# Tile context built with linearize=True for the two-phase filtered-resampling and spectral-gate attention kernel

A Trainium2 kernel in Tile, reviewed for correctness before it was run.

## The reference

~~~python
import numpy as np
import jax
import jax.numpy as jnp
def _softmax(x, axis=-1):
    return jax.nn.softmax(x, axis=axis)
def _gelu(x):
    return jax.nn.gelu(x, approximate=True)
def _silu(x):
    return jax.nn.silu(x)
def _sigmoid(x):
    return jax.nn.sigmoid(x)
def _layernorm(x, axis=-1, eps=1e-5):
    m = jnp.mean(x, axis=axis, keepdims=True)
    v = jnp.var(x, axis=axis, keepdims=True)
    return (x - m) / jnp.sqrt(v + eps)
def _scatter_add(tgt, idx, src, axis=0):
    return tgt.at[idx].add(src)
def _segment_sum(src, seg, n):
    return jax.ops.segment_sum(src, seg, n)
kernel_name = 'mk_conv_seq_d2_conv_nchw64_d1e6c0'
def setup_inputs(seed: int = 0):
    np.random.seed(seed)
    _w = jnp.asarray
    def _rec_inputs():
        import jax
        import jax.numpy as jnp
        _gk = jax.random.key(seed)
        x = 0.000266 + 1 * jax.random.normal(jax.random.fold_in(_gk, 1), (16, 64, 128, 128), jnp.float32)
        return x
    x = _rec_inputs()
    def _L0_conv_setup():
        import jax, jax.numpy as jnp
        import numpy as np
        L = 1
        U = 2
        Q = 0.5
        NUMTAPS = 7
        KAISER_BETA = 6.0
        def make_kaiser_filter(fc, numtaps, beta=KAISER_BETA):
            m = np.arange(numtaps) - (numtaps - 1) / 2.0
            h = 2.0 * fc * np.sinc(2.0 * fc * m) * np.kaiser(numtaps, beta)
            h = h / h.sum()
            return h.astype(np.float32)
        def upfirdn2d(x, f, up=1, down=1, padding=0, gain=1.0):
            B, C, H, W = x.shape
            if up > 1:
                x = x.reshape(B, C, H, 1, W, 1)
                x = jnp.pad(x, ((0, 0), (0, 0), (0, 0), (0, up - 1), (0, 0), (0, up - 1)))
                x = x.reshape(B, C, H * up, W * up)
            p = int(padding)
            if p > 0:
                x = jnp.pad(x, ((0, 0), (0, 0), (p, p), (p, p)))
            fk = (f * jnp.asarray(gain, x.dtype) ** 0.5)[::-1].astype(x.dtype)
            k = fk.shape[0]
            Hc, Wc = (x.shape[2], x.shape[3])
            xf = x.reshape(B * C, 1, Hc, Wc)
            xf = jax.lax.conv_general_dilated(xf, fk.reshape(1, 1, 1, k), (1, 1), 'VALID')
            xf = jax.lax.conv_general_dilated(xf, fk.reshape(1, 1, k, 1), (1, 1), 'VALID')
            x = xf.reshape(B, C, xf.shape[2], xf.shape[3])
            if down > 1:
                x = x[:, :, ::down, ::down]
            return x
        key = jax.random.key(seed)
        x = jax.random.normal(key, (16, 64, 128, 128), dtype=jnp.float32)
        fc = 1.0 / (2.0 * L * U)
        lpf = jnp.asarray(make_kaiser_filter(fc, NUMTAPS))
        return {'x': x, 'lpf': lpf}
    _L0_conv_all = _L0_conv_setup()
    _L0_conv_in = {k: v for k, v in _L0_conv_all.items() if k in ('lpf', )}
    del _L0_conv_all
    def _L1_conv_setup():
        import jax, jax.numpy as jnp
        import numpy as np
        from jax import lax
        B, C, H, W = (4, 64, 128, 128)
        NUM_HEADS = 4
        D = C // NUM_HEADS
        SR1, SR2 = (8, 16)
        RED = 4
        EPS = 1e-05
        def _layernorm(x, gamma, beta):
            mu = jnp.mean(x, axis=-1, keepdims=True)
            var = jnp.var(x, axis=-1, keepdims=True)
            return (x - mu) * lax.rsqrt(var + EPS) * gamma + beta
        def _conv(x, w, stride, pad='VALID', groups=1):
            return lax.conv_general_dilated(x, w, (stride, stride), pad, dimension_numbers=('NCHW', 'OIHW', 'NCHW'), feature_group_count=groups)
        def _forward(x, fg_w1, fg_w2, q_w, q_b, sr1_w, sr1_b, ln1_g, ln1_b, kv1_w, kv1_b, sr2_w, sr2_b, ln2_g, ln2_b, kv2_w, kv2_b, dw_w, proj_w, proj_b):
            b, c, h, w = x.shape
            n = h * w
            spec = jnp.fft.rfft2(x, norm='ortho')
            mag = jnp.abs(spec)
            hid = jax.nn.gelu(jnp.einsum('bchw,oc->bohw', mag, fg_w1), approximate=False)
            gate = jax.nn.sigmoid(jnp.einsum('bchw,oc->bohw', hid, fg_w2))
            x_gated = jnp.fft.irfft2(spec * gate, s=(h, w), norm='ortho')
            xf = x + x_gated
            x_flat = xf.reshape(b, c, n).transpose(0, 2, 1)
            q = (x_flat @ q_w + q_b).reshape(b, n, NUM_HEADS, D).transpose(0, 2, 1, 3)
            def kv_path(sr_w, sr_b, ln_g, ln_b, kv_w, kv_b, stride):
                xs = _conv(xf, sr_w, stride) + sr_b[None, :, None, None]
                _, _, hs, ws = xs.shape
                xs_flat = _layernorm(xs.reshape(b, c, hs * ws).transpose(0, 2, 1), ln_g, ln_b)
                kv = xs_flat @ kv_w + kv_b
                k, v = (kv[..., :c], kv[..., c:])
                v_sp = v.transpose(0, 2, 1).reshape(b, c, hs, ws)
                v_sp = _conv(v_sp, dw_w, 1, pad=((1, 1), (1, 1)), groups=c)
                v = v_sp.reshape(b, c, hs * ws).transpose(0, 2, 1)
                return (k, v)
            k1, v1 = kv_path(sr1_w, sr1_b, ln1_g, ln1_b, kv1_w, kv1_b, SR1)
            k2, v2 = kv_path(sr2_w, sr2_b, ln2_g, ln2_b, kv2_w, kv2_b, SR2)
            k = jnp.concatenate([k1, k2], axis=1)
            v = jnp.concatenate([v1, v2], axis=1)
            nk = k.shape[1]
            k = k.reshape(b, nk, NUM_HEADS, D).transpose(0, 2, 1, 3)
            v = v.reshape(b, nk, NUM_HEADS, D).transpose(0, 2, 1, 3)
            scale = D ** (-0.5)
            attn = jax.nn.softmax(jnp.einsum('bhqd,bhkd->bhqk', q, k) * scale, axis=-1)
            out = jnp.einsum('bhqk,bhkd->bhqd', attn, v)
            out = out.transpose(0, 2, 1, 3).reshape(b, n, c)
            out = out @ proj_w + proj_b
            return out.transpose(0, 2, 1).reshape(b, c, h, w) + x
        key = jax.random.key(seed)
        ks = jax.random.split(key, 20)
        g = lambda i, shape, s=0.02: jax.random.normal(ks[i], shape, dtype=jnp.float32) * s
        inp = {'x': jax.random.normal(ks[0], (B, C, H, W), dtype=jnp.float32), 'fg_w1': g(1, (C // RED, C)), 'fg_w2': g(2, (C, C // RED)), 'q_w': g(3, (C, C)), 'q_b': g(4, (C,)), 'sr1_w': g(5, (C, C, SR1, SR1)), 'sr1_b': g(6, (C,)), 'ln1_g': 1.0 + g(7, (C,), 0.1), 'ln1_b': g(8, (C,), 0.1), 'kv1_w': g(9, (C, 2 * C)), 'kv1_b': g(10, (2 * C,)), 'sr2_w': g(11, (C, C, SR2, SR2)), 'sr2_b': g(12, (C,)), 'ln2_g': 1.0 + g(13, (C,), 0.1), 'ln2_b': g(14, (C,), 0.1), 'kv2_w': g(15, (C, 2 * C)), 'kv2_b': g(16, (2 * C,)), 'dw_w': g(17, (C, 1, 3, 3)), 'proj_w': g(18, (C, C)), 'proj_b': g(19, (C,))}
        return inp
    _L1_conv_all = _L1_conv_setup()
    _L1_conv_in = {k: v for k, v in _L1_conv_all.items() if k in ('fg_w1', 'fg_w2', 'q_w', 'q_b', 'sr1_w', 'sr1_b', 'ln1_g', 'ln1_b', 'kv1_w', 'kv1_b', 'sr2_w', 'sr2_b', 'ln2_g', 'ln2_b', 'kv2_w', 'kv2_b', 'dw_w', 'proj_w', 'proj_b', )}
    del _L1_conv_all
    return {
        "x": x,
        "L0_conv_lpf": _L0_conv_in["lpf"],
        "L1_conv_fg_w1": _L1_conv_in["fg_w1"],
        "L1_conv_fg_w2": _L1_conv_in["fg_w2"],
        "L1_conv_q_w": _L1_conv_in["q_w"],
        "L1_conv_q_b": _L1_conv_in["q_b"],
        "L1_conv_sr1_w": _L1_conv_in["sr1_w"],
        "L1_conv_sr1_b": _L1_conv_in["sr1_b"],
        "L1_conv_ln1_g": _L1_conv_in["ln1_g"],
        "L1_conv_ln1_b": _L1_conv_in["ln1_b"],
        "L1_conv_kv1_w": _L1_conv_in["kv1_w"],
        "L1_conv_kv1_b": _L1_conv_in["kv1_b"],
        "L1_conv_sr2_w": _L1_conv_in["sr2_w"],
        "L1_conv_sr2_b": _L1_conv_in["sr2_b"],
        "L1_conv_ln2_g": _L1_conv_in["ln2_g"],
        "L1_conv_ln2_b": _L1_conv_in["ln2_b"],
        "L1_conv_kv2_w": _L1_conv_in["kv2_w"],
        "L1_conv_kv2_b": _L1_conv_in["kv2_b"],
        "L1_conv_dw_w": _L1_conv_in["dw_w"],
        "L1_conv_proj_w": _L1_conv_in["proj_w"],
        "L1_conv_proj_b": _L1_conv_in["proj_b"],
    }
def reference(x, L0_conv_lpf, L1_conv_fg_w1, L1_conv_fg_w2, L1_conv_q_w, L1_conv_q_b, L1_conv_sr1_w, L1_conv_sr1_b, L1_conv_ln1_g, L1_conv_ln1_b, L1_conv_kv1_w, L1_conv_kv1_b, L1_conv_sr2_w, L1_conv_sr2_b, L1_conv_ln2_g, L1_conv_ln2_b, L1_conv_kv2_w, L1_conv_kv2_b, L1_conv_dw_w, L1_conv_proj_w, L1_conv_proj_b):
    import jax
    import jax.numpy as jnp
    def _L0_conv_ref(x, lpf):
        import jax, jax.numpy as jnp
        import numpy as np
        L = 1
        U = 2
        Q = 0.5
        NUMTAPS = 7
        KAISER_BETA = 6.0
        def make_kaiser_filter(fc, numtaps, beta=KAISER_BETA):
            m = np.arange(numtaps) - (numtaps - 1) / 2.0
            h = 2.0 * fc * np.sinc(2.0 * fc * m) * np.kaiser(numtaps, beta)
            h = h / h.sum()
            return h.astype(np.float32)
        def upfirdn2d(x, f, up=1, down=1, padding=0, gain=1.0):
            B, C, H, W = x.shape
            if up > 1:
                x = x.reshape(B, C, H, 1, W, 1)
                x = jnp.pad(x, ((0, 0), (0, 0), (0, 0), (0, up - 1), (0, 0), (0, up - 1)))
                x = x.reshape(B, C, H * up, W * up)
            p = int(padding)
            if p > 0:
                x = jnp.pad(x, ((0, 0), (0, 0), (p, p), (p, p)))
            fk = (f * jnp.asarray(gain, x.dtype) ** 0.5)[::-1].astype(x.dtype)
            k = fk.shape[0]
            Hc, Wc = (x.shape[2], x.shape[3])
            xf = x.reshape(B * C, 1, Hc, Wc)
            xf = jax.lax.conv_general_dilated(xf, fk.reshape(1, 1, 1, k), (1, 1), 'VALID')
            xf = jax.lax.conv_general_dilated(xf, fk.reshape(1, 1, k, 1), (1, 1), 'VALID')
            x = xf.reshape(B, C, xf.shape[2], xf.shape[3])
            if down > 1:
                x = x[:, :, ::down, ::down]
            return x
        B, C, H, W = x.shape
        q_in = jnp.quantile(x.reshape(B, C, -1), Q, axis=-1)
        x = x + jax.nn.relu(-q_in)[:, :, None, None]
        padding = lpf.shape[0] - 1
        y = upfirdn2d(x, lpf, up=U, padding=padding, gain=float(U) ** 2)
        y = jnp.maximum(y, 0.0)
        y = upfirdn2d(y, lpf, down=U, padding=0, gain=1.0)
        return y
    def _L1_conv_ref(x, fg_w1, fg_w2, q_w, q_b, sr1_w, sr1_b, ln1_g, ln1_b, kv1_w, kv1_b, sr2_w, sr2_b, ln2_g, ln2_b, kv2_w, kv2_b, dw_w, proj_w, proj_b):
        import jax, jax.numpy as jnp
        import numpy as np
        from jax import lax
        B, C, H, W = (4, 64, 128, 128)
        NUM_HEADS = 4
        D = C // NUM_HEADS
        SR1, SR2 = (8, 16)
        RED = 4
        EPS = 1e-05
        def _layernorm(x, gamma, beta):
            mu = jnp.mean(x, axis=-1, keepdims=True)
            var = jnp.var(x, axis=-1, keepdims=True)
            return (x - mu) * lax.rsqrt(var + EPS) * gamma + beta
        def _conv(x, w, stride, pad='VALID', groups=1):
            return lax.conv_general_dilated(x, w, (stride, stride), pad, dimension_numbers=('NCHW', 'OIHW', 'NCHW'), feature_group_count=groups)
        def _forward(x, fg_w1, fg_w2, q_w, q_b, sr1_w, sr1_b, ln1_g, ln1_b, kv1_w, kv1_b, sr2_w, sr2_b, ln2_g, ln2_b, kv2_w, kv2_b, dw_w, proj_w, proj_b):
            b, c, h, w = x.shape
            n = h * w
            spec = jnp.fft.rfft2(x, norm='ortho')
            mag = jnp.abs(spec)
            hid = jax.nn.gelu(jnp.einsum('bchw,oc->bohw', mag, fg_w1), approximate=False)
            gate = jax.nn.sigmoid(jnp.einsum('bchw,oc->bohw', hid, fg_w2))
            x_gated = jnp.fft.irfft2(spec * gate, s=(h, w), norm='ortho')
            xf = x + x_gated
            x_flat = xf.reshape(b, c, n).transpose(0, 2, 1)
            q = (x_flat @ q_w + q_b).reshape(b, n, NUM_HEADS, D).transpose(0, 2, 1, 3)
            def kv_path(sr_w, sr_b, ln_g, ln_b, kv_w, kv_b, stride):
                xs = _conv(xf, sr_w, stride) + sr_b[None, :, None, None]
                _, _, hs, ws = xs.shape
                xs_flat = _layernorm(xs.reshape(b, c, hs * ws).transpose(0, 2, 1), ln_g, ln_b)
                kv = xs_flat @ kv_w + kv_b
                k, v = (kv[..., :c], kv[..., c:])
                v_sp = v.transpose(0, 2, 1).reshape(b, c, hs, ws)
                v_sp = _conv(v_sp, dw_w, 1, pad=((1, 1), (1, 1)), groups=c)
                v = v_sp.reshape(b, c, hs * ws).transpose(0, 2, 1)
                return (k, v)
            k1, v1 = kv_path(sr1_w, sr1_b, ln1_g, ln1_b, kv1_w, kv1_b, SR1)
            k2, v2 = kv_path(sr2_w, sr2_b, ln2_g, ln2_b, kv2_w, kv2_b, SR2)
            k = jnp.concatenate([k1, k2], axis=1)
            v = jnp.concatenate([v1, v2], axis=1)
            nk = k.shape[1]
            k = k.reshape(b, nk, NUM_HEADS, D).transpose(0, 2, 1, 3)
            v = v.reshape(b, nk, NUM_HEADS, D).transpose(0, 2, 1, 3)
            scale = D ** (-0.5)
            attn = jax.nn.softmax(jnp.einsum('bhqd,bhkd->bhqk', q, k) * scale, axis=-1)
            out = jnp.einsum('bhqk,bhkd->bhqd', attn, v)
            out = out.transpose(0, 2, 1, 3).reshape(b, n, c)
            out = out @ proj_w + proj_b
            return out.transpose(0, 2, 1).reshape(b, c, h, w) + x
        return _forward(x, fg_w1, fg_w2, q_w, q_b, sr1_w, sr1_b, ln1_g, ln1_b, kv1_w, kv1_b, sr2_w, sr2_b, ln2_g, ln2_b, kv2_w, kv2_b, dw_w, proj_w, proj_b)
    def _gn(v, G=32, eps=1e-5):
        B_, C_, H_, W_ = v.shape
        g = v.reshape(B_, G, C_ // G, H_, W_)
        m = jnp.mean(g, axis=(2, 3, 4), keepdims=True)
        s = jnp.var(g, axis=(2, 3, 4), keepdims=True)
        return ((g - m) / jnp.sqrt(s + eps)).reshape(v.shape)
    def _ln_c(v, eps=1e-6):
        m = jnp.mean(v, axis=1, keepdims=True)
        s = jnp.var(v, axis=1, keepdims=True)
        return (v - m) / jnp.sqrt(s + eps)
    def _ln_t(v, eps=1e-5):
        m = jnp.mean(v, axis=-1, keepdims=True)
        s = jnp.var(v, axis=-1, keepdims=True)
        return (v - m) / jnp.sqrt(s + eps)
    def _to_tokens(v):
        B_, C_, H_, W_ = v.shape
        return v.reshape(B_, C_, H_ * W_).transpose(0, 2, 1)
    def _from_tokens(t, like):
        B_, C_, H_, W_ = like.shape
        return t.transpose(0, 2, 1).reshape(B_, C_, H_, W_)
    x = _L0_conv_ref(x, L0_conv_lpf)
    x = _L1_conv_ref(x, L1_conv_fg_w1, L1_conv_fg_w2, L1_conv_q_w, L1_conv_q_b, L1_conv_sr1_w, L1_conv_sr1_b, L1_conv_ln1_g, L1_conv_ln1_b, L1_conv_kv1_w, L1_conv_kv1_b, L1_conv_sr2_w, L1_conv_sr2_b, L1_conv_ln2_g, L1_conv_ln2_b, L1_conv_kv2_w, L1_conv_kv2_b, L1_conv_dw_w, L1_conv_proj_w, L1_conv_proj_b)
    return x
_drawn_inputs = setup_inputs
def setup_inputs(seed=0):
    import zlib
    import numpy as np
    out = dict(_drawn_inputs(seed))
    spreads = {}
    factors = {'L1_conv_fg_w1': 8.0,
     'L1_conv_fg_w2': 8.0,
     'L1_conv_q_w': 8.0,
     'L1_conv_q_b': 8.0,
     'L1_conv_sr1_w': 8.0,
     'L1_conv_sr1_b': 8.0,
     'L1_conv_ln1_g': 8.0,
     'L1_conv_ln1_b': 8.0,
     'L1_conv_kv1_w': 8.0,
     'L1_conv_kv1_b': 8.0,
     'L1_conv_sr2_w': 8.0,
     'L1_conv_sr2_b': 35.538,
     'L1_conv_ln2_g': 8.0,
     'L1_conv_ln2_b': 8.0,
     'L1_conv_kv2_w': 8.0,
     'L1_conv_kv2_b': 24.511,
     'L1_conv_dw_w': 8.0,
     'L1_conv_proj_w': 8.0,
     'L1_conv_proj_b': 8.0}
    for name, (base, spread) in spreads.items():
        noise = np.random.default_rng([zlib.crc32(name.encode()), seed]).standard_normal(out[name].shape)
        drawn = base * np.exp(spread * noise) if base else spread * noise
        out[name] = jnp.asarray(drawn.astype(out[name].dtype))
    for name, factor in factors.items():
        out[name] = (out[name] * factor).astype(out[name].dtype)
    return out
~~~

## The kernel before

This version passed the check below.

~~~python
from contextlib import ExitStack
import numpy as np
import concourse.bass as bass
import concourse.tile as tile
from concourse import mybir
from concourse._compat import with_exitstack
F32 = mybir.dt.float32
I32 = mybir.dt.int32
U8 = mybir.dt.uint8
AF = mybir.ActivationFunctionType
ALU = mybir.AluOpType
AX = mybir.AxisListType
PSUM = bass.MemoryType.PSUM
DRAM = bass.MemoryType.DRAM
B, C, H, W = 16, 64, 128, 128
NPIX = H * W
HALF = NPIX // 2
NH, D = 4, 16
RED = 16
NK1, NK2 = 256, 64
NK = NK1 + NK2
OUT0 = (0, 43, 85)
UPN = 91
UPT = 3 * UPN
WING = 127
SIDE = 61
MID0, MIDN, MIDU = 61, 6, 17
KY = 65
RANK = (NPIX - 1) // 2
BIG = 3.0e38
_CST = [
    ("ident", 128), ("nident", 128), ("pair", 128), ("swap", 128), ("ones", 128),
    ("fh", 128), ("fwc", 128), ("fws", 128), ("fwn", 128),
    ("iv1", 256), ("iv2", 256), ("ihc", 128), ("ihs", 128),
]
_W1 = [
    ("ut", UPT), ("uw", WING), ("um", 32), ("dw", 2 * 64), ("dm", 4 * MIDN), ("dtp", 3 * 128), ("w1", 32), ("w2", 128),
]
_W2 = [
    ("k1", 128), ("k2", 128), ("v1", 64), ("v2", 64), ("q", 128), ("proj", 64), ("lng1", 1), ("lnb1", 1),
    ("lng2", 1), ("lnb2", 1), ("kb1", 1), ("vb1", 1), ("kb2", 1), ("vb2", 1), ("qb", 1), ("projb", 1), ("dw", 9),
    ("srb1", 1), ("srb2", 1),
]
def _cols(spec):
    at, o = {}, 0
    for n, w in spec:
        at[n] = slice(o, o + w)
        o += w
    return at, o
CST_AT, CST_N = _cols(_CST)
W1_AT, W1_N = _cols(_W1)
W2_AT, W2_N = _cols(_W2)
def _constants():
    c = np.zeros((128, CST_N), np.float64)
    i = np.arange(128)
    c[:, CST_AT["ident"]] = np.eye(128)
    c[:, CST_AT["nident"]] = -np.eye(128)
    c[:, CST_AT["pair"]] = (i[:, None] % 64) == (i[None, :] % 64)
    c[:, CST_AT["swap"]] = i[None, :] == (i[:, None] + 64) % 128
    c[:, CST_AT["ones"]] = 1.0
    turn = (i[:, None] * i[None, :]) % 128
    cos = np.cos(2 * np.pi * turn / 128)
    sin = np.sin(2 * np.pi * turn / 128)
    cos[turn % 64 == 32] = 0.0
    sin[turn % 64 == 0] = 0.0
    c[:, CST_AT["fh"]] = np.concatenate([cos[:, :65], -sin[:, 1:64]], 1)
    c[:, CST_AT["fwc"]] = cos / 128
    c[:, CST_AT["fws"]] = sin / 128
    c[:, CST_AT["fwn"]] = -sin / 128
    c[:, CST_AT["iv1"]] = np.concatenate([cos, sin], 1)
    c[:, CST_AT["iv2"]] = np.concatenate([-sin, cos], 1)
    fold = np.where((i == 0) | (i == 64), 1.0, 2.0)[:, None] / 128
    ihc, ihs = fold * cos, -fold * sin
    ihs[0] = ihc[64]
    c[:, CST_AT["ihc"]] = np.concatenate([ihc[:64], ihc[:64]])
    c[:, CST_AT["ihs"]] = np.concatenate([ihs[:64], ihs[:64]])
    vinit = np.zeros((128, 384), np.float32)
    for h in range(NH):
        for j in range(2):
            vinit[:, 128 * j + 32 * h + 16 : 128 * j + 32 * h + 32] = 1.0
        r, at = 64 * (h % 2), 256 + 64 * (h // 2) + 32 * (h % 2)
        vinit[r : r + 64, at + 16 : at + 32] = 1.0
    return c.astype(np.float32), vinit
@with_exitstack
def spectral_gate_attention(ctx: ExitStack, tc: tile.TileContext, x, cst, vinit, w1, w2, sr1, sr2, out):
    nc = tc.nc
    const = ctx.enter_context(tc.tile_pool(name="const", bufs=1))
    dram = ctx.enter_context(tc.tile_pool(name="dram", bufs=1, space=DRAM))
    csb = const.tile([128, CST_N], F32, name="csb")
    nc.sync.dma_start(out=csb, in_=cst)
    def cs(name, rows=128):
        return csb[0:rows, CST_AT[name]]
    ident = cs("ident")
    zd = [dram.tile([C, H, W], F32, name=f"zd{b}") for b in range(B)]
    xfd = [dram.tile([C, H, W], F32, name=f"xfd{b}") for b in range(B)]
    phase1(tc, nc, cs, ident, x, w1, zd, xfd)
    phase2(tc, nc, cs, ident, vinit, w2, sr1, sr2, zd, xfd, out)
@with_exitstack
def phase1(ctx, tc, nc, cs, ident, x, w1, zd, xfd):
    G = 4
    NG = C // G
    wp = ctx.enter_context(tc.tile_pool(name="p1w", bufs=1))
    big = ctx.enter_context(tc.tile_pool(name="p1big", bufs=1))
    small = ctx.enter_context(tc.tile_pool(name="p1small", bufs=2))
    st = ctx.enter_context(tc.tile_pool(name="p1s", bufs=22))
    work = ctx.enter_context(tc.tile_pool(name="p1work", bufs=2))
    io = ctx.enter_context(tc.tile_pool(name="p1io", bufs=3))
    ps2 = ctx.enter_context(tc.tile_pool(name="p1ps2", bufs=3, space=PSUM))
    ps1 = ctx.enter_context(tc.tile_pool(name="p1ps1", bufs=2, space=PSUM))
    w1s = wp.tile([128, W1_N], F32, name="w1s")
    nc.sync.dma_start(out=w1s, in_=w1)
    ut = w1s[:, W1_AT["ut"]]
    uw = w1s[:, W1_AT["uw"]]
    um = w1s[:, W1_AT["um"]]
    dw = w1s[:, W1_AT["dw"]].rearrange("p (k n) -> p k n", k=2)
    dm = w1s[:, W1_AT["dm"]]
    dtp = w1s[:, W1_AT["dtp"]].rearrange("p (j n) -> p j n", j=3)
    w1b = w1s[:, W1_AT["w1"]]
    w2b = w1s[:, W1_AT["w2"]]
    def bank(name):
        return ps1.tile([128, 512], F32, name=name, tag="b1")
    def banks(name):
        return ps2.tile([128, 2, 512], F32, name=name, tag="b2")
    shifts = {}
    def tofloat(key, name):
        m = small.tile([128, 1], I32, name=f"m{name}", tag="mm")
        nc.vector.tensor_scalar(m, key, 31, 0x7FFFFFFF, ALU.arith_shift_right, ALU.bitwise_and)
        f = small.tile([128, 1], I32, name=f"f{name}", tag="mf", bufs=3)
        nc.vector.tensor_tensor(f, key, m, ALU.bitwise_xor)
        return f.bitcast(F32)
    def median(b):
        xm = big.tile([128, HALF], F32, name=f"xm{b}", tag="xm")
        xv = x[b].rearrange("c (f h) w -> f c (h w)", f=2)
        for f in range(2):
            nc.sync.dma_start(out=xm[64 * f : 64 * f + 64, :], in_=xv[f])
        hit = big.tile([128, HALF], U8, name=f"hit{b}", tag="hit")
        key = small.tile([128, 1], I32, name=f"key{b}", tag="key")
        nc.vector.memset(key, -(1 << 31))
        yield
        for bit in range(31, -1, -1):
            n = f"{b}_{bit}"
            step = (1 << bit) - (1 << 32 if bit == 31 else 0)
            cand = small.tile([128, 1], I32, name=f"cand{n}", tag="cand")
            nc.vector.tensor_scalar(cand, key, step, None, ALU.bitwise_xor)
            thr = tofloat(cand, n)
            cnt = small.tile([128, 1], F32, name=f"cnt{n}", tag="cnt")
            nc.vector.tensor_scalar(hit, xm, thr, None, ALU.is_lt, ALU.add, accum_out=cnt)
            tot = bank(f"tot{n}")
            nc.tensor.matmul(tot[:, 0:1], cs("pair"), cnt, start=True, stop=True)
            keep = small.tile([128, 1], I32, name=f"keep{n}", tag="keep")
            nc.vector.tensor_scalar(keep, tot[:, 0:1], float(RANK), None, ALU.is_le)
            nc.vector.copy_predicated(key, keep, cand)
            yield
        low = tofloat(key, f"{b}_low")
        cnt = small.tile([128, 1], F32, name=f"above{b}", tag="cnt")
        nc.vector.tensor_scalar(hit, xm, low, None, ALU.is_gt, ALU.add, accum_out=cnt)
        tot = bank(f"atot{b}")
        nc.tensor.matmul(tot[:, 0:1], cs("pair"), cnt, start=True, stop=True)
        same = small.tile([128, 1], I32, name=f"same{b}", tag="keep")
        nc.vector.tensor_scalar(same, tot[:, 0:1], float(NPIX - RANK - 2), None, ALU.is_le)
        NS = 16
        L = HALF // NS
        least = small.tile([128, NS], F32, name=f"least{b}", tag="least")
        for s in range(NS):
            cut = slice(s * L, (s + 1) * L)
            up = work.tile([128, L], F32, name=f"up{b}_{s}", tag="up")
            nc.gpsimd.memset(up, BIG)
            nc.vector.copy_predicated(up, hit[:, cut], xm[:, cut])
            nc.vector.tensor_reduce(least[:, s : s + 1], up, AX.X, ALU.min)
        high = small.tile([128, 1], F32, name=f"high{b}", tag="high")
        nc.vector.tensor_reduce(high, least, AX.X, ALU.min)
        other = bank(f"oth{b}")
        nc.tensor.matmul(other[:, 0:1], cs("swap"), high, start=True, stop=True)
        nc.vector.tensor_tensor(high, high, other[:, 0:1], ALU.min)
        nc.vector.copy_predicated(high, same, low)
        hh = small.tile([128, 1], F32, name=f"hh{b}", tag="hh")
        nc.vector.tensor_scalar(hh, high, 0.5, None, ALU.mult)
        q = small.tile([128, 1], F32, name=f"q{b}", tag="q")
        nc.vector.scalar_tensor_tensor(q, low, 0.5, hh, ALU.mult, ALU.add)
        s = small.tile([128, 1], F32, name=f"s{b}", tag="s")
        nc.vector.tensor_scalar(s, q, -1.0, 0.0, ALU.mult, ALU.max)
        diag = small.tile([64, 64], F32, name=f"diag{b}", tag="diag")
        nc.vector.tensor_scalar(diag, ident[0:64, 0:64], s[0:64], None, ALU.mult)
        row = bank(f"row{b}")
        nc.tensor.matmul(row[:, 0:64], cs("ones", 64), diag, start=True, stop=True)
        sb = small.tile([128, 64], F32, name=f"sb{b}", tag="sb")
        nc.vector.tensor_copy(sb, row[:, 0:64])
        shifts[b] = sb
        yield
    x4s, a_s, r_s, t4s, zs, fs, specs = {}, {}, {}, {}, {}, {}, {}
    def load(b, g):
        c0 = G * g
        x4 = io.tile([128, G, W], F32, name=f"x4{b}_{g}", tag="x4")
        nc.sync.dma_start(out=x4, in_=x[b, c0 : c0 + G].rearrange("c h w -> h c w"))
        nc.gpsimd.tensor_tensor(
            x4, x4, shifts[b][:, c0 : c0 + G].unsqueeze(2).to_broadcast([128, G, W]), ALU.add
        )
        x4s[b, g] = x4
    def up_rows(b, g, p):
        n = f"{b}_{g}{p}"
        a_ps = banks(f"aps{n}")
        for i in range(2):
            nc.tensor.matmul(a_ps[:, i, 0:UPT], x4s[b, g][:, 2 * p + i, :], ut, start=True, stop=True)
        a = work.tile([128, 2, UPT], F32, name=f"a{n}", tag="a", bufs=3)
        nc.scalar.copy(a, a_ps[:, :, 0:UPT])
        a_s[b, g, p] = a
    def up_cols(b, g, p):
        n = f"{b}_{g}{p}"
        a = a_s[b, g, p]
        r = work.tile([WING, 2, 2, UPT], F32, name=f"r{n}", tag="r")
        for i in range(2):
            r_ps = banks(f"rps{n}{i}")
            for k in range(2):
                half = slice(64 * k, 64 * k + 64)
                nc.tensor.matmul(r_ps[0:WING, k, 0:UPT], uw[half], a[half, i, :], start=True, stop=True)
            nc.scalar.activation(r[:, i], r_ps[0:WING, :, 0:UPT], AF.Relu, scale=4.0)
        r_s[b, g, p] = r
        if p == 0:
            return
        m_ps = bank(f"mps{n}")
        for q in range(2):
            a = a_s.pop((b, g, q))
            for i in range(2):
                s = 32 * (2 * q + i)
                nc.tensor.matmul(m_ps[s : s + 32, 0:UPT], um, a[:, i, :], start=True, stop=True)
        rm = work.tile([128, UPT], F32, name=f"rm{n}", tag="rm")
        nc.scalar.activation(rm, m_ps[:, 0:UPT], AF.Relu, scale=4.0)
        r_s[b, g] = rm
    def down_cols(b, g, p):
        n = f"{b}_{g}{p}"
        r = r_s.pop((b, g, p))
        if p == 0:
            t4s[b, g] = work.tile([UPN, 3, G, W], F32, name=f"t4{n}", tag="t4")
        t4 = t4s[b, g]
        t_ps = banks(f"tps{n}")
        for i in range(2):
            for j in range(3):
                for k in range(2):
                    at = 128 * j + 64 * k
                    nc.tensor.matmul(
                        t_ps[0:UPN, i, at : at + 64],
                        r[:, i, k, UPN * j : UPN * j + UPN],
                        dw[0:WING, k, :],
                        start=True,
                        stop=True,
                    )
        if p == 1:
            rm = r_s.pop((b, g))
            for j in range(3):
                nc.tensor.matmul(
                    t_ps[0:UPN, 0, 384 + 24 * j : 408 + 24 * j],
                    rm[:, UPN * j : UPN * j + UPN],
                    dm,
                    start=True,
                    stop=True,
                )
        for i in range(2):
            nc.scalar.copy(
                t4[:, :, 2 * p + i, :], t_ps[0:UPN, i, 0:384].rearrange("p (j w) -> p j w", j=3)
            )
        if p == 1:
            for j in range(3):
                nc.scalar.copy(
                    t4[:, j, :, MID0 : MID0 + MIDN],
                    t_ps[0:UPN, 0, 384 + 24 * j : 408 + 24 * j].rearrange("p (g w) -> p g w", g=G),
                )
    def down_rows(b, g):
        n = f"{b}_{g}"
        c0 = G * g
        t4 = t4s.pop((b, g))
        z_ps = bank(f"zps{n}")
        for j in range(3):
            nc.tensor.matmul(
                z_ps, dtp[0:UPN, j, :], t4[:, j].rearrange("p g w -> p (g w)"), start=(j == 0), stop=(j == 2)
            )
        z = io.tile([128, G, W], F32, name=f"z{n}", tag="z")
        nc.scalar.copy(z, z_ps.rearrange("p (g w) -> p g w", g=G))
        nc.gpsimd.dma_start(out=zd[b][c0 : c0 + G].rearrange("c h w -> h c w"), in_=z)
        zs[b, g] = z
    def fourier_rows(b, g):
        n = f"{b}_{g}"
        z = zs.pop((b, g))
        f_ps = bank(f"fps{n}")
        for i in range(G):
            nc.tensor.matmul(f_ps[:, 128 * i : 128 * i + 128], z[:, i, :], cs("fh"), start=True, stop=True)
        f = work.tile([128, G, 128], F32, name=f"f{n}", tag="f")
        nc.scalar.copy(f, f_ps.rearrange("p (g k) -> p g k", g=G))
        fs[b, g] = f
    def fourier_cols(b, g):
        n = f"{b}_{g}"
        f = fs.pop((b, g))
        s_ps = banks(f"sps{n}")
        sv = s_ps[:, :, 0 : G * KY].rearrange("p r (g k) -> p r g k", g=G)
        re, im = f[:, :, 0:KY], f[:, :, KY:128]
        nc.tensor.matmul(sv[:, 0], cs("fwc"), re, start=True, stop=False)
        nc.tensor.matmul(sv[:, 0, :, 1:64], cs("fws"), im, start=False, stop=True)
        nc.tensor.matmul(sv[:, 1], cs("fwn"), re, start=True, stop=False)
        nc.tensor.matmul(sv[:, 1, :, 1:64], cs("fwc"), im, start=False, stop=True)
        s = st.tile([128, 2, G, KY], F32, name=f"sp{n}", tag="sp")
        nc.scalar.copy(s, sv)
        specs[b, g] = s
    gates = {}
    def gate(b):
        mag = big.tile([128, KY, C], F32, name=f"mag{b}", tag="mag")
        for g in range(NG):
            q1 = work.tile([128, G, KY], F32, name=f"q1{b}_{g}", tag="q1")
            nc.scalar.activation(q1, specs[b, g][:, 0], AF.Square)
            q2 = work.tile([128, G, KY], F32, name=f"q2{b}_{g}", tag="q2")
            nc.gpsimd.tensor_tensor(q2, specs[b, g][:, 1], specs[b, g][:, 1], ALU.mult)
            nc.gpsimd.tensor_tensor(q1, q1, q2, ALU.add)
            nc.scalar.activation(mag[:, :, G * g : G * g + G].rearrange("p k g -> p g k"), q1, AF.Sqrt)
            if g % 8 == 7:
                yield
        hid = big.tile([128, 2, 512], F32, name=f"hid{b}", tag="hid")
        for r in range(2):
            h_ps = bank(f"hps{b}_{r}")
            for q in range(4):
                t_ps = bank(f"mt{b}_{r}{q}")
                for i in range(4):
                    k = 2 * (16 * r + 4 * q + i)
                    nc.tensor.transpose(
                        t_ps[:, 128 * i : 128 * i + 128], mag[:, k : k + 2, :].rearrange("p k c -> p (k c)"), ident
                    )
                mt = work.tile([128, 512], F32, name=f"mts{b}_{r}{q}", tag="mt")
                nc.scalar.copy(mt, t_ps)
                nc.tensor.matmul(h_ps[32 * q : 32 * q + 32, :], w1b, mt, start=True, stop=True)
                if q == 1:
                    yield
            nc.scalar.activation(hid[:, r, :], h_ps, AF.Gelu)
            yield
        t_ps = bank(f"mtl{b}")
        nc.tensor.transpose(t_ps[0:64, 0:128], mag[:, KY - 1, :], ident)
        mt = work.tile([128, 512], F32, name=f"mtls{b}", tag="mt")
        nc.scalar.copy(mt[0:64, 0:128], t_ps[0:64, 0:128])
        h_ps = bank(f"hpsl{b}")
        nc.tensor.matmul(h_ps[0:16, 0:128], w1b[0:64, 0:16], mt[0:64, 0:128], start=True, stop=True)
        hidl = work.tile([16, 128], F32, name=f"hidl{b}", tag="hidl")
        nc.scalar.activation(hidl, h_ps[0:16, 0:128], AF.Gelu)
        gt = big.tile([128, C, KY], F32, name=f"gt{b}", tag="gt")
        for r in range(2):
            for q in range(4):
                g_ps = bank(f"gps{b}_{r}{q}")
                for i in range(4):
                    nc.tensor.matmul(
                        g_ps[:, 128 * i : 128 * i + 128],
                        hid[32 * q : 32 * q + 32, r, 128 * i : 128 * i + 128],
                        w2b[32 * q : 32 * q + 32, :],
                        start=True,
                        stop=True,
                    )
                k = 8 * (4 * r + q)
                nc.scalar.activation(
                    gt[:, :, k : k + 8].rearrange("p c k -> p k c"),
                    g_ps.rearrange("p (k c) -> p k c", c=C),
                    AF.Sigmoid,
                )
            yield
        g_ps = bank(f"gpsl{b}")
        nc.tensor.matmul(g_ps[:, 0:64], hidl, w2b[0:16, 0:64], start=True, stop=True)
        nc.scalar.activation(gt[:, :, KY - 1], g_ps[:, 0:64], AF.Sigmoid)
        gates[b] = gt
        yield
    bts = {}
    def open_gate(b, g):
        s = specs[b, g]
        c0 = G * g
        gg = gates[b][:, c0 : c0 + G, :]
        nc.gpsimd.tensor_scalar(gg, gg, 1.0, None, ALU.add)
        for r in range(2):
            nc.gpsimd.tensor_tensor(s[:, r], s[:, r], gg, ALU.mult)
        nc.gpsimd.tensor_tensor(s[:, 0, :, 0], s[:, 0, :, 0], s[:, 1, :, KY - 1], ALU.subtract)
        nc.gpsimd.tensor_tensor(s[:, 1, :, 0], s[:, 1, :, 0], s[:, 0, :, KY - 1], ALU.add)
    def inverse_cols(b, g):
        n = f"{b}_{g}"
        s = specs.pop((b, g))
        b_ps = bank(f"bps{n}")
        for q in range(2):
            for r in range(2):
                for i in range(2):
                    nc.tensor.matmul(
                        b_ps[64 * i : 64 * i + 64, 256 * q : 256 * q + 256],
                        s[:, r, 2 * q + i, 0:64],
                        cs("iv2" if r else "iv1"),
                        start=(r == 0),
                        stop=(r == 1),
                    )
        bt = work.tile([128, 2, 2, W], F32, name=f"bt{n}", tag="bt")
        nc.scalar.copy(bt, b_ps.rearrange("p (q r w) -> p r q w", q=2, r=2))
        bts[b, g] = bt
    def inverse_rows(b, g):
        n = f"{b}_{g}"
        c0 = G * g
        bt = bts.pop((b, g))
        o_ps = banks(f"ops{n}")
        for r in range(2):
            for i in range(2):
                half = slice(64 * i, 64 * i + 64)
                nc.tensor.matmul(
                    o_ps[:, i, 0:256],
                    cs("ihs" if r else "ihc")[half],
                    bt[half, r].rearrange("p q w -> p (q w)"),
                    start=(r == 0),
                    stop=(r == 1),
                )
        xf = io.tile([128, G, W], F32, name=f"xf{n}", tag="xf")
        nc.scalar.copy(
            xf.rearrange("p (q i) w -> p i q w", i=2), o_ps[:, :, 0:256].rearrange("p i (q w) -> p i q w", q=2)
        )
        nc.gpsimd.dma_start(out=xfd[b][c0 : c0 + G].rearrange("c h w -> h c w"), in_=xf)
    U = 2 * NG
    FIRST = 14
    def at(u):
        return (u // U, (u % U) // 2, u % 2) if 0 <= u < B * U else None
    for _ in median(0):
        pass
    load(0, 0)
    up_rows(0, 0, 0)
    running, net = None, None
    for u in range(B * U + FIRST + NG + 2):
        b, v = u // U, u % U
        if v == 0 and b + 1 < B:
            running = median(b + 1)
        if running is not None:
            for _ in range(2 if v < 8 else 1):
                next(running, None)
        if v % 2 == 0 and at(u + 2):
            load(*at(u + 2)[:2])
        if v == 5 and 1 <= b <= B:
            net = gate(b - 1)
        if net is not None:
            next(net, None)
        w = u - FIRST - U
        for k, stage in ((-1, open_gate), (0, inverse_cols), (1, inverse_rows)):
            q = w - k
            if q >= 0 and q % U < NG and q // U < B:
                stage(q // U, q % U)
        if at(u + 1):
            up_rows(*at(u + 1))
        if at(u):
            up_cols(*at(u))
        if at(u - 1):
            down_cols(*at(u - 1))
        for k, stage in ((3, down_rows), (4, fourier_rows), (5, fourier_cols)):
            if (u - k) % 2 == 0 and at(u - k):
                stage(*at(u - k)[:2])
@with_exitstack
def phase2(ctx, tc, nc, cs, ident, vinit, w2, sr1, sr2, zd, xfd, out):
    N = 512
    wp = ctx.enter_context(tc.tile_pool(name="p2w", bufs=1))
    kvp = ctx.enter_context(tc.tile_pool(name="p2kv", bufs=2))
    ks = ctx.enter_context(tc.tile_pool(name="p2ks", bufs=1))
    sm = ctx.enter_context(tc.tile_pool(name="p2small", bufs=2))
    io = ctx.enter_context(tc.tile_pool(name="p2io", bufs=3))
    pp = ctx.enter_context(tc.tile_pool(name="p2p", bufs=4))
    pss = ctx.enter_context(tc.tile_pool(name="p2pss", bufs=3, space=PSUM))
    psm = ctx.enter_context(tc.tile_pool(name="p2psm", bufs=1, space=PSUM))
    psa = ctx.enter_context(tc.tile_pool(name="p2psa", bufs=1, space=PSUM))
    w2s = wp.tile([128, W2_N], F32, name="w2s")
    nc.sync.dma_start(out=w2s, in_=w2)
    s1 = wp.tile([128, 4, 8, C], F32, name="s1")
    nc.sync.dma_start(out=s1, in_=sr1)
    s2 = wp.tile([128, 8, 16, C], F32, name="s2")
    nc.sync.dma_start(out=s2, in_=sr2)
    vbs, nms = [], []
    for i in range(2):
        vb = wp.tile([128, 384], F32, name=f"vb{i}", tag=f"vb{i}")
        nc.sync.dma_start(out=vb, in_=vinit)
        vbs.append(vb)
        nm = wp.tile([128, 4, 128], F32, name=f"nm{i}", tag=f"nm{i}")
        nc.gpsimd.memset(nm, 0.0)
        nms.append(nm)
    eps = wp.tile([128, 1], F32, name="eps")
    nc.vector.memset(eps, 1e-5)
    def wt(name, rows=64):
        return w2s[0:rows, W2_AT[name]]
    wq = wt("q", 128)
    qb = wt("qb", 128)
    projw = wt("proj", 128)
    projb = wt("projb", 128)
    dw = wt("dw")
    def misc(name):
        return psm.tile([128, 512], F32, name=name, tag="m")
    def pair(name):
        return pss.tile([128, 2, 512], F32, name=name, tag="s")
    def load_image(b):
        xp = kvp.tile([128, H // 2, W], F32, name=f"xp{b}", tag="xp")
        v = xfd[b].rearrange("c (r y) w -> y c r w", y=2)
        for y in range(2):
            nc.sync.dma_start(out=xp[64 * y : 64 * y + 64], in_=v[y])
        return xp
    def keys_values(b, xp):
        p1 = xp.rearrange("p (a d) (e f) -> p a d e f", d=4, f=8)
        p2 = xp.rearrange("p (a d) (e f) -> p a d e f", d=8, f=16)
        c1, c2 = slice(0, NK1), slice(NK1, NK)
        xs = ks.tile([64, NK], F32, name=f"xs{b}", tag="xs")
        for src, wgt, nd, nf, cols, bias in ((p1, s1, 4, 8, c1, "srb1"), (p2, s2, 8, 16, c2, "srb2")):
            c_ps = misc(f"cp{b}_{nd}")
            for d in range(nd):
                for f in range(nf):
                    nc.tensor.matmul(
                        c_ps[0:64, cols],
                        wgt[:, d, f, :],
                        src[:, :, d, :, f],
                        start=(d == 0 and f == 0),
                        stop=(d == nd - 1 and f == nf - 1),
                    )
            nc.vector.tensor_scalar(xs[:, cols], c_ps[0:64, cols], wt(bias), None, ALU.add)
        n_ps = misc(f"mean{b}")
        nc.tensor.matmul(n_ps[0:64, 0:NK], cs("ones", 64)[:, 0:64], xs, start=True, stop=True)
        xc = ks.tile([64, NK], F32, name=f"xc{b}", tag="xc")
        nc.vector.scalar_tensor_tensor(xc, n_ps[0:64, 0:NK], -1.0 / C, xs, ALU.mult, ALU.add)
        sq = ks.tile([64, NK], F32, name=f"sq{b}", tag="sq")
        nc.vector.tensor_tensor(sq, xc, xc, ALU.mult)
        q_ps = misc(f"var{b}")
        nc.tensor.matmul(q_ps[0:64, 0:NK], cs("ones", 64)[:, 0:64], sq, start=True, stop=True)
        sd = ks.tile([64, NK], F32, name=f"sd{b}", tag="sd")
        nc.scalar.activation(sd, q_ps[0:64, 0:NK], AF.Sqrt, scale=1.0 / C, bias=eps[0:64])
        rs = ks.tile([64, NK], F32, name=f"rs{b}", tag="rs")
        nc.vector.reciprocal(rs, sd)
        nc.vector.tensor_tensor(xc, xc, rs, ALU.mult)
        yt = ks.tile([64, NK], F32, name=f"yt{b}", tag="yt")
        nc.vector.tensor_scalar(yt[:, c1], xc[:, c1], wt("lng1"), wt("lnb1"), ALU.mult, ALU.add)
        nc.vector.tensor_scalar(yt[:, c2], xc[:, c2], wt("lng2"), wt("lnb2"), ALU.mult, ALU.add)
        k_ps = misc(f"kp{b}")
        nc.tensor.matmul(k_ps[:, c1], wt("k1"), yt[:, c1], start=True, stop=True)
        nc.tensor.matmul(k_ps[:, c2], wt("k2"), yt[:, c2], start=True, stop=True)
        kg = kvp.tile([128, NK], F32, name=f"kg{b}", tag="kg")
        nc.vector.tensor_scalar(kg[:, c1], k_ps[:, c1], wt("kb1", 128), D**-0.5, ALU.add, ALU.mult)
        nc.vector.tensor_scalar(kg[:, c2], k_ps[:, c2], wt("kb2", 128), D**-0.5, ALU.add, ALU.mult)
        v_ps = misc(f"vp{b}")
        nc.tensor.matmul(v_ps[0:64, c1], wt("v1"), yt[:, c1], start=True, stop=True)
        nc.tensor.matmul(v_ps[0:64, c2], wt("v2"), yt[:, c2], start=True, stop=True)
        vt = ks.tile([64, NK + NK2], F32, name=f"vt{b}", tag="vt")
        for size, cols, bias in ((16, c1, "vb1"), (8, c2, "vb2")):
            pad = ks.tile([64, size + 2, size + 2], F32, name=f"pad{b}_{size}", tag=f"pad{size}")
            nc.gpsimd.memset(pad, 0.0)
            nc.vector.tensor_scalar(
                pad[:, 1 : size + 1, 1 : size + 1],
                v_ps[0:64, cols].rearrange("p (a e) -> p a e", a=size),
                wt(bias),
                None,
                ALU.add,
            )
            o = vt[:, cols].rearrange("p (a e) -> p a e", a=size)
            for tap in range(9):
                src = pad[:, tap // 3 : tap // 3 + size, tap % 3 : tap % 3 + size]
                wgt = dw[:, tap : tap + 1]
                if tap == 0:
                    nc.vector.tensor_scalar(o, src, wgt, None, ALU.mult)
                else:
                    nc.vector.scalar_tensor_tensor(o, src, wgt, o, ALU.mult, ALU.add)
        nc.vector.tensor_copy(vt[:, NK : NK + NK2], vt[:, c2])
        t_ps = misc(f"vtp{b}")
        for j in range(3):
            nc.tensor.transpose(t_ps[:, 64 * j : 64 * j + 64], vt[:, 128 * j : 128 * j + 128], ident[0:64, 0:64])
        vb = vbs[b % 2]
        nc.scalar.copy(
            vb[:, 0:256].rearrange("p (a r) -> p a r", r=32)[:, :, 0:D],
            t_ps[:, 0:128].rearrange("p (a d) -> p a d", d=D),
        )
        for i in range(2):
            r = slice(64 * i, 64 * i + 64)
            nc.scalar.copy(
                vb[r, 256:384].rearrange("p (a r) -> p a r", r=64)[:, :, 32 * i : 32 * i + D],
                t_ps[r, 128:192].rearrange("p (a i d) -> p a i d", i=2, d=D)[:, :, i],
            )
        return kg, vb
    xas, zrs, qs, qts, ops = {}, {}, {}, {}, {}
    def load_chunk(b, p):
        n = f"{b}_{p}"
        cut = slice(p * N, (p + 1) * N)
        xa = io.tile([128, N], F32, name=f"xa{n}", tag="xa")
        zr = io.tile([128, N], F32, name=f"zr{n}", tag="zr")
        for t, src in ((xa, xfd), (zr, zd)):
            v = src[b].rearrange("c (f h) w -> f c (h w)", f=2)
            for f in range(2):
                nc.sync.dma_start(out=t[64 * f : 64 * f + 64, :], in_=v[f][:, cut])
        xas[b, p], zrs[b, p] = xa, zr
    def queries(b, p):
        xa = xas.pop((b, p))
        q_ps = pair(f"qp{b}_{p}")
        for f in range(2):
            r = slice(64 * f, 64 * f + 64)
            nc.tensor.matmul(q_ps[:, f, :], wq[r], xa[r], start=True, stop=True)
        q = sm.tile([128, 2, N], F32, name=f"q{b}_{p}", tag="q")
        nc.scalar.activation(q, q_ps, AF.Identity, bias=qb)
        qs[b, p] = q
    count = [0]
    def maxima(b, p, f):
        n = f"{b}_{p}_{f}"
        if f == 0:
            queries(b, p)
        q, kg = qs[b, p], kv[b][0]
        nm = nms[count[0] % 2]
        count[0] += 1
        nv = nm.rearrange("p a (h r) -> p a h r", r=32)
        for qb_ in range(4):
            cols = slice(128 * qb_, 128 * qb_ + 128)
            for g in range(2):
                m_ps = pair(f"ma{n}{qb_}{g}")
                for i in range(2):
                    r = slice(32 * (2 * g + i), 32 * (2 * g + i) + 32)
                    nc.tensor.matmul(m_ps[:, i, 0:NK], q[r, f, cols], kg[r, :], start=True, stop=True)
                nc.vector.tensor_reduce(
                    nv[:, qb_, 2 * g : 2 * g + 2, D], m_ps[:, :, 0:NK], AX.X, ALU.max, negate=True
                )
                yield
        t_ps = misc(f"nmt{n}")
        for qb_ in range(4):
            nc.tensor.transpose(t_ps[:, 128 * qb_ : 128 * qb_ + 128], nm[:, qb_, :], ident)
        qt = sm.tile([128, N], F32, name=f"qt{n}", tag="qt")
        nc.vector.tensor_tensor(qt, q[:, f, :], t_ps, ALU.add)
        qts[b, p, f] = qt
        yield
    def weigh(b, p, f, other):
        n = f"{b}_{p}_{f}"
        kg, vb = kv[b]
        qt = qts.pop((b, p, f))
        av = psa.tile([128, N], F32, name=f"av{n}", tag="av")
        es = []
        def values(k):
            e = es[k]
            if k < 4:
                for i in range(2):
                    h = 2 * (k % 2) + i
                    at = 128 * (k // 2) + 32 * h
                    nc.tensor.matmul(
                        av[32 * h : 32 * h + 32, :], vb[:, at : at + 32], e[:, i, :], start=(k < 2), stop=(k >= 2)
                    )
            else:
                for g in range(2):
                    at = 256 + 64 * g
                    nc.tensor.matmul(
                        av[64 * g : 64 * g + 64, :], vb[:, at : at + 64], e[:, g, :], start=False, stop=True,
                        skip_group_check=True,
                    )
        for k in range(5):
            s_ps = pair(f"ss{n}{k}")
            if k < 4:
                at = 128 * (k // 2)
                for i in range(2):
                    h = 2 * (k % 2) + i
                    r = slice(32 * h, 32 * h + 32)
                    nc.tensor.matmul(s_ps[:, i, :], kg[r, at : at + 128], qt[r, :], start=True, stop=True)
            else:
                for i in range(2):
                    for g in range(2):
                        h = 2 * g + i
                        r = slice(32 * h, 32 * h + 32)
                        nc.tensor.matmul(
                            s_ps[64 * i : 64 * i + 64, g, :], kg[r, NK1:NK], qt[r, :], start=True, stop=True
                        )
            e = pp.tile([128, 2, N], F32, name=f"e{n}{k}", tag="e")
            nc.scalar.activation(e, s_ps, AF.Exp)
            es.append(e)
            for _ in range(2):
                next(other, None)
            if k:
                values(k - 1)
        for _ in other:
            pass
        values(4)
        at = sm.tile([128, N // 32, 32], F32, name=f"at{n}", tag="at")
        nc.vector.transpose(at.rearrange("p a r -> p (a r)"), av)
        rd = sm.tile([128, N // 32], F32, name=f"rd{n}", tag="rd")
        nc.vector.reciprocal(rd, at[:, :, D])
        nc.vector.tensor_tensor(
            at[:, :, 0:D], at[:, :, 0:D], rd.unsqueeze(2).to_broadcast([128, N // 32, D]), ALU.mult
        )
        on = sm.tile([128, N], F32, name=f"on{n}", tag="on")
        nc.vector.transpose(on, at.rearrange("p a r -> p (a r)"))
        ops[b, p, f] = on
    def project(b, p):
        o_ps = misc(f"pj{b}_{p}")
        for f in range(2):
            nc.tensor.matmul(
                o_ps[64 * f : 64 * f + 64, :], projw, ops.pop((b, p, f)), start=True, stop=True
            )
        cut = slice(p * N, (p + 1) * N)
        ot = io.tile([128, N], F32, name=f"ot{b}_{p}", tag="ot")
        nc.vector.scalar_tensor_tensor(ot, o_ps, projb, zrs.pop((b, p)), ALU.add, ALU.add)
        ov = out[b].rearrange("c (f h) w -> f c (h w)", f=2)
        for h in range(2):
            nc.gpsimd.dma_start(out=ov[h][:, cut], in_=ot[64 * h : 64 * h + 64, :])
    NP = HALF // N
    blocks = [(b, p, f) for b in range(B) for p in range(NP) for f in range(2)]
    kv = {0: keys_values(0, load_image(0))}
    load_chunk(0, 0)
    for _ in maxima(*blocks[0]):
        pass
    done, xp = None, None
    for i, (b, p, f) in enumerate(blocks):
        if f == 0:
            if p == 0 and b + 1 < B:
                xp = load_image(b + 1)
            if p == NP // 2 and b + 1 < B:
                kv[b + 1] = keys_values(b + 1, xp)
            if i + 2 < len(blocks):
                load_chunk(*blocks[i + 2][:2])
        weigh(b, p, f, maxima(*blocks[i + 1]) if i + 1 < len(blocks) else iter(()))
        if f == 0 and done is not None:
            project(*done)
        if f == 1:
            done = (b, p)
    project(*done)
def kernel(**inputs):
    import concourse.bacc as bacc
    from concourse.bass_utils import run_bass_kernel_spmd
    a = {k.replace("L0_conv_", "").replace("L1_conv_", ""): np.asarray(v) for k, v in inputs.items()}
    cst, vinit = _constants()
    lpf = a["lpf"]
    w1 = np.zeros((128, W1_N), np.float32)
    up = np.zeros((H, 2 * H + 6), np.float32)
    down = np.zeros((UPN, 43), np.float32)
    for k in range(7):
        up[np.arange(H), 2 * np.arange(H) + k] = lpf[k]
        down[2 * np.arange(43) + k, np.arange(43)] = lpf[6 - k]
        for i in range(2):
            at = W1_AT["dw"].start + 64 * i + 3 * i
            w1[2 * np.arange(SIDE) + k, at + np.arange(SIDE)] = lpf[6 - k]
        for i in range(4):
            at = W1_AT["dm"].start + MIDN * i
            w1[32 * i + 2 * np.arange(MIDN) + k, at + np.arange(MIDN)] = lpf[6 - k]
    o = W1_AT["ut"].start
    for j in range(3):
        w1[:, o + UPN * j : o + UPN * j + UPN] = up[:, 2 * OUT0[j] : 2 * OUT0[j] + UPN]
        skip = int(j == 2)
        at = W1_AT["dtp"].start + 128 * j + OUT0[j]
        w1[0:UPN, at + skip : at + 43] = down[:, skip:43]
    o = W1_AT["uw"].start
    w1[0:64, o : o + WING] = up[0:64, 0:WING]
    w1[64:128, o : o + WING] = up[64:128, 2 * H + 5 - WING : 2 * H + 5]
    o = W1_AT["um"].start
    w1[:, o : o + MIDU] = up[:, 2 * MID0 : 2 * MID0 + MIDU]
    f1, f2 = a["fg_w1"].T, a["fg_w2"].T
    for i in range(2):
        at = W1_AT["w1"].start + RED * i
        w1[C * i : C * i + C, at : at + RED] = f1
        for q in range(4):
            at = W1_AT["w2"].start + C * i
            w1[32 * q + RED * i : 32 * q + RED * i + RED, at : at + C] = f2
    w2 = np.zeros((128, W2_N), np.float32)
    for h in range(NH):
        c, r = slice(D * h, D * h + D), slice(32 * h, 32 * h + D)
        for s in ("1", "2"):
            w2[0:64, W2_AT["k" + s]][:, r] = a[f"kv{s}_w"][:, 0:64][:, c]
            w2[r, W2_AT["kb" + s].start] = a[f"kv{s}_b"][0:64][c]
            w2[32 * h + D, W2_AT["kb" + s].start] = D**0.5
        for i in range(2):
            w2[64 * i : 64 * i + 64, W2_AT["q"]][:, r] = a["q_w"][:, c]
        w2[r, W2_AT["qb"].start] = a["q_b"][c]
        w2[r, W2_AT["proj"]] = a["proj_w"][c]
    for s in ("1", "2"):
        w2[0:64, W2_AT["lng" + s].start] = a[f"ln{s}_g"]
        w2[0:64, W2_AT["lnb" + s].start] = a[f"ln{s}_b"]
        w2[0:64, W2_AT["v" + s]] = a[f"kv{s}_w"][:, 64:128]
        w2[0:64, W2_AT["vb" + s].start] = a[f"kv{s}_b"][64:128]
        w2[0:64, W2_AT["srb" + s].start] = a[f"sr{s}_b"]
    w2[:, W2_AT["projb"].start] = np.concatenate([a["proj_b"], a["proj_b"]])
    w2[0:64, W2_AT["dw"]] = a["dw_w"].reshape(64, 9)
    sr = []
    for s, k in (("1", 8), ("2", 16)):
        w = a[f"sr{s}_w"].reshape(C, C, k // 2, 2, k).transpose(3, 1, 2, 4, 0)
        sr.append(np.ascontiguousarray(w.reshape(2 * C, k // 2, k, C)))
    arrays = {
        "x": np.ascontiguousarray(a["x"]), "cst": cst, "vinit": vinit,
        "w1": w1, "w2": w2, "sr1": sr[0], "sr2": sr[1],
    }
    nc = bacc.Bacc("TRN2", target_bir_lowering=False, num_devices=1)
    args = [
        nc.dram_tensor(n, v.shape, mybir.dt.from_np(v.dtype), kind="ExternalInput").ap() for n, v in arrays.items()
    ]
    res = nc.dram_tensor("result", (B, C, H, W), F32, kind="ExternalOutput").ap()
    with tile.TileContext(nc) as tc:
        spectral_gate_attention(tc, *args, res)
    r = run_bass_kernel_spmd(nc, [arrays], core_ids=[0])
    return r.results[0]["result"]
~~~

## The change

The kernel text already interleaves its stages by hand: phase 1 runs the median, resampling, Fourier and gate stages at fixed offsets, and phase 2 runs the maxima of the next block inside `weigh` of the current one. This version asks Tile to keep that written order by opening the context with `linearize=True`, rather than letting the scheduler choose among ready instructions. No arithmetic, tile, pool or layout changes.

~~~diff
--- before.py
+++ after.py
@@ -770,8 +770,8 @@
     args = [
         nc.dram_tensor(n, v.shape, mybir.dt.from_np(v.dtype), kind="ExternalInput").ap() for n, v in arrays.items()
     ]
     res = nc.dram_tensor("result", (B, C, H, W), F32, kind="ExternalOutput").ap()
-    with tile.TileContext(nc) as tc:
+    with tile.TileContext(nc, linearize=True) as tc:
         spectral_gate_attention(tc, *args, res)
     r = run_bass_kernel_spmd(nc, [arrays], core_ids=[0])
     return r.results[0]["result"]
~~~

## The check

The check is the build for the chip, then a run in the instruction-level simulator with its race detector on. The run must end, and the outputs must be finite and agree with the reference within bounds. The ways it can end:

A. it passes
B. a data race: two accesses to the same memory (SBUF, PSUM or DRAM) that nothing orders, a PSUM bank conflict among them
C. a semaphore race: a wait that different increments can meet, or an increment or clear that is not ordered with a wait and can change what the wait sees
D. deadlock or hang: instructions wait on each other for ever, whether the build finds the cycle, the simulator stops, or the run times out
E. NaN or inf turns up in an output or on the way
F. wrong values: finite, but they differ from the reference by more than the check allows
G. a read of memory that was never written or still holds another tile's data, or an access out of bounds
H. the build refuses the kernel: no space, an operand or instruction that the hardware rules do not allow, or a check of the builder such as low-precision accumulation
I. the chip stops the program with an error

## The review, before the run

The only edit is `tile.TileContext(nc, linearize=True)`. Operands, shapes, layouts, constants and numerics are those of a version that passed. Extra ordering can only remove races.

What can break is slot supply. If instructions must issue in the order written, then at each tile's first write a slot of its tag must already be free from earlier text. A release that comes later in the text no longer helps. So every tag needs its live count in program order.

**Phase 1**
- `x4`: at most 2 live, 3 slots.
- `a`: at odd u, `up_rows(u+1)` writes while a(u-1) and a(u) are still needed by the `m_ps` matmuls. That is 3 of 3, safe.
- `r`: `up_cols(u)` precedes `down_cols(u-1)`, 2 of 2.
- `t4`: `down_cols` of group g+1 precedes `down_rows` of group g, 2 of 2.
- `bt`: `inverse_cols` precedes the previous `inverse_rows`, 2 of 2.
- `sp`: written at 32b+2g+5, last read at 32b+46+g. The peak is 16+5 = 21 of 22.
- `sb`: two images overlap from v=25, 2 of 2.
- `xm`, `hit`, `mag`, `hid`, `gt`: one slot each. Each image's use ends before the next image's first write. The median ends at v=25, the gate at v=13 and `open_gate` at v=28.
- Tag `b1`: `h_ps` stays open across a yield. Every other user takes one bank and empties it before the next, so 2 suffice.
- Tag `b2`: each tile is evicted at once.

**Phase 2**
- `pss`: each `ss`, `ma` or `qp` tile is evicted before the next is written.
- Tags `m` and `av`: one slot each, used strictly in sequence.
- `e`: `values(k-1)` follows e(k), 2 of 4.
- `qt`: 1 of 2. `kg`: 2 of 2, and `xp`: 1 of 2.
- `zr`: `load_chunk(p+2)` runs while zr(p) and zr(p+1) await `project`, 3 of 3.
- `vbs` and `nms`: persistent buffers alternated by hand. The last reader precedes the next writer in the text.

**Place of least trust: `on`.** It is `sm.tile([128, N], F32, name=f"on{n}", tag="on")`, and `sm` has `bufs=2`. Its reader is `project`, through `ops.pop((b, p, f))`. The loop calls `weigh(...)` first and only then `if f == 0 and done is not None: project(*done)`. Trips:
- i=0, block (0,0,0): `weigh` writes `on0_0_0`. `done` is None, so nothing is projected.
- i=1, block (0,0,1): `weigh` writes `on0_0_1`, then `done = (0, 0)`. Both slots are now held.
- i=2, block (0,1,0): `weigh` ends with `nc.vector.transpose(on, ...)`, the first write of `on0_1_0`. `project(0, 0)`, the only reader of the two older tiles, follows in the text.

Three tiles are live over two slots. Without linearization this resolves. The `project(0, 0)` matmuls need only the older `on` tiles, `projw` and the free `m` bank, so the scheduler can issue them before the blocked transpose.

With written order enforced, the transpose waits for a release that needs the `project` matmuls. Those matmuls may not precede the transpose. That is a cycle, and it occurs at the third block. Slot allocation happens during scheduling, so it should appear at build time, before any simulation.

Moving `project(*done)` ahead of `weigh`, or giving `on` three slots, would remove it.

The remaining doubt is what the flag does. If it only serialises execution after slots and order are chosen, the old reordering survives and the kernel passes. A name of this kind more naturally means dependencies along the traced order, present while the scheduler allocates.

Chances: A 14%, B 1%, C 1%, D 79%, E 0.5%, F 1%, G 1%, H 2%, I 0.5%.

Forecast: D

## The result

The version deadlocked.

~~~text
DeadlockException: Deadlock detected!
Tile on0_1_0_43293 (needed by I-43294, InstStreamTranspose from kernel.py::671) is waiting for a slot of tag 'on' of pool 'p2small' (bufs=2); all of that tag's slots are held by on0_0_0_43114, on0_0_1_43203.
If the tiles on a line above must be live at the same time, raise bufs= for their tag or give some of them another tag.
  line 774, in kernel: with tile.TileContext(nc, linearize=True) as tc:
~~~

## The repair

A later version passed the same check. Against the failing version:

~~~diff
--- before.py
+++ after.py
@@ -1,4 +1,4 @@
-from contextlib import ExitStack
+from contextlib import ExitStack, nullcontext
 import numpy as np
 import concourse.bass as bass
 import concourse.tile as tile
@@ -188,12 +188,15 @@
         shifts[b] = sb
         yield
     x4s, a_s, r_s, t4s, zs, fs, specs = {}, {}, {}, {}, {}, {}, {}
+    shifted = []
     def load(b, g):
         c0 = G * g
         x4 = io.tile([128, G, W], F32, name=f"x4{b}_{g}", tag="x4")
         nc.sync.dma_start(out=x4, in_=x[b, c0 : c0 + G].rearrange("c h w -> h c w"))
-        nc.gpsimd.tensor_tensor(
-            x4, x4, shifts[b][:, c0 : c0 + G].unsqueeze(2).to_broadcast([128, G, W]), ALU.add
+        shifted.append(
+            nc.gpsimd.tensor_tensor(
+                x4, x4, shifts[b][:, c0 : c0 + G].unsqueeze(2).to_broadcast([128, G, W]), ALU.add
+            ).ins
         )
         x4s[b, g] = x4
     def up_rows(b, g, p):
@@ -433,7 +436,8 @@
         for k, stage in ((-1, open_gate), (0, inverse_cols), (1, inverse_rows)):
             q = w - k
             if q >= 0 and q % U < NG and q // U < B:
-                stage(q // U, q % U)
+                with tc.issue_after(shifted[-1]) if k < 0 else nullcontext():
+                    stage(q // U, q % U)
         if at(u + 1):
             up_rows(*at(u + 1))
         if at(u):
@@ -771,7 +775,7 @@
         nc.dram_tensor(n, v.shape, mybir.dt.from_np(v.dtype), kind="ExternalInput").ap() for n, v in arrays.items()
     ]
     res = nc.dram_tensor("result", (B, C, H, W), F32, kind="ExternalOutput").ap()
-    with tile.TileContext(nc, linearize=True) as tc:
+    with tile.TileContext(nc) as tc:
         spectral_gate_attention(tc, *args, res)
     r = run_bass_kernel_spmd(nc, [arrays], core_ids=[0])
     return r.results[0]["result"]
~~~

## Which parts matter

Each of these was run through the same check:

- only the part of the repair at lines 1 to 1 (from `from contextlib import ExitStack`) of the failing version: deadlocked, as before
- only the part of the repair at lines 191 to 191 (from `def load(b, g):`) of the failing version: deadlocked, as before
- only the part of the repair at lines 774 to 774 (from `with tile.TileContext(nc, linearize=True) as tc:`) of the failing version: passed the check

## Why

**The fault.** The edit `with tile.TileContext(nc, linearize=True) as tc:` removed a freedom that phase 2 depends on. The lines that depend on it are the `on` tile in `weigh` and the place of `project` in the block loop.

`on = sm.tile([128, N], F32, name=f"on{n}", tag="on")` comes from pool `p2small`, opened with `bufs=2`. Its only reader is the matmul in `project`, which takes it through `ops.pop((b, p, f))`. The list `blocks` runs (0,0,0), (0,0,1), (0,1,0), and so on. In code order:

- Trip 0 ends `weigh` with `nc.vector.transpose(on, at.rearrange("p a r -> p (a r)"))`, which writes `on0_0_0`. `done` is None, so nothing is projected.
- Trip 1 writes `on0_0_1` in the same way and sets `done = (0, 0)`. Both slots are now held.
- Trip 2 calls `weigh` before `project`. Its last transpose is the first write of `on0_1_0`: this is the waiter.
- Only after that, still in trip 2, comes `project(*done)`. It holds the reads of `on0_0_0` and `on0_0_1` that would release the two slots.

The waiter therefore stands before the reads that would free its slot. In written order, the transpose waits for a slot held by `on0_0_0` and `on0_0_1`. Those two tiles wait for matmuls that may not be issued before the transpose. The message names exactly this: `on0_1_0` waiting, its slots held by the other two. It points at line 774 because the schedule is made when the context is left. The instruction itself is reported at `kernel.py::671`.

Without the flag the same text has a way out. The matmuls of `project(0, 0)` need the two older `on` tiles, `projw` and a bank of tag `m`. The last `m` tile before them in the text is the `nmt` tile of the next block's `maxima`, which does not depend on `on0_1_0`. The scheduler can issue them while the transpose waits. The version before the change passed with this same loop.

**The repair.** The line that removes the fault is the return to `with tile.TileContext(nc) as tc:`; on its own it passed the check. It takes back the change. It is a real cure, since a schedule then exists, but the loop still writes three `on` tiles over two slots before the first read. It still relies on the scheduler moving `project` forward.

The rest of the repair has no part in this failure. The import of `nullcontext` alone and `shifted = []` alone both deadlocked as before. The list appended to in `load` and the `tc.issue_after(shifted[-1])` block order `open_gate` behind the latest shift add on GpSimd in phase 1. They touch neither `on` nor `project`. They were not run apart from the rest, but the passing one-line run shows that they are not needed.

**Not settled.** No run kept the flag and gave `on` a third slot, or moved `project(*done)` ahead of `weigh`. Either would break this cycle by the count above; both are not run. The tool reported one tag, so the runs do not show whether another tag would block next under the flag. What `linearize=True` does internally is inferred from its name and from the two outcomes.

## On a chip

No program was produced: the deadlock was found while the schedule was being built, so nothing could reach a chip and do harm there. This rests on the tool message and the code; nothing shown runs this order on hardware.

## The review in hindsight

The review forecast D and named the tag, the pool, the trip and the three tiles that the message prints. The deciding step was to recount live tiles tag by tag in program order, because under the flag "A release that comes later in the text no longer helps". That led to the `on` tile, whose reader is in `project`, called after the next `weigh`.

The walk over trips 0, 1 and 2 then gave three live tiles over two slots. Its account of why the earlier version built also agrees with the run in which only the flag was removed.

The meaning of the flag was left as an open doubt, which was fair, since nothing in the code defines it. The two remedies it offered are sound by the same count but were not run.

## What to carry to other kernels

When a change takes reordering away from the scheduler, recount every tag's live tiles in written order, up to the first write that needs a slot. A reader that stands after the next first write of its tag costs at least one slot more. Look first at software-pipelined loops where the consumer is called after the next producer, as `project(*done)` is after `weigh`. A kernel that builds with a free scheduler may still depend on reordering for its slots, so an earlier pass does not show that its written order is feasible.
